# A change to a kernel

A Trainium2 kernel in raw Bass. Each change is traced through the code before it is run; then its result is given, and at the end why.

## The inputs

From the reference program:

~~~python
kernel_name = 'mk_conv_seq_d2_conv_nchw512_r2_3fd8e4'
~~~

The reference program's inputs, by name, type and shape:

~~~text
x: float32 [2, 256, 48, 48]
L0_conv_Wq: float32 [256, 256]
L0_conv_bq: float32 [256]
L0_conv_Wk: float32 [256, 256]
L0_conv_bk: float32 [256]
L0_conv_Wv: float32 [256, 256]
L0_conv_bv: float32 [256]
L0_conv_Wo: float32 [256, 256]
L0_conv_bo: float32 [256]
L0_conv_W1: float32 [1024, 256]
L0_conv_b1: float32 [1024]
L0_conv_g1: float32 [1024]
L0_conv_be1: float32 [1024]
L0_conv_W2: float32 [256, 1024]
L0_conv_b2: float32 [256]
L0_conv_g2: float32 [256]
L0_conv_be2: float32 [256]
L1_conv_g: float32 [1, 256, 1, 1]
L1_conv_w_qkv: float32 [768, 256]
L1_conv_w_out: float32 [256, 256]
L1_conv_b_out: float32 [256]
~~~

## The kernel

This version passes the check below. Parts that the changes do not touch are left out, as marked.

~~~python
from contextlib import ExitStack
import numpy as np
import concourse.bass as bass
from concourse import mybir
F32 = mybir.dt.float32
F32R = mybir.dt.float32r
I32 = mybir.dt.int32
ALU = mybir.AluOpType
ACT = mybir.ActivationFunctionType
AX = mybir.AxisListType
P = 128
B, C, N = 2, 256, 48 * 48
KC = C // P
HEADS, D = 8, 32
# ... lines 15 to 19 left out
BANK = 512
PAIR = 2 * P
PAIRS = N // PAIR
MCH = N // P
PRE = 6
PCOLS = N // PRE
PM = PCOLS // P
# ... lines 27 to 37 left out
NTG = len(TGROUPS)
def cols(start, n):
    return slice(start, start + n) if isinstance(start, int) else bass.ds(start, n)
class Tally:
    semaphore = None
def wait_alone(engine, semaphore, value):
    engine.wait_ge(semaphore, value)
    engine.sem_inc(Tally.semaphore, 1)
def constants(nc, ctx):
    sb = lambda name, shape, dt=F32: ctx.enter_context(nc.sbuf_tensor(name, shape, dt))
    k = {
        "ident": sb("ident", [P, P]),
        "ones": sb("ones", [P, P]),
        "ones_r": sb("ones_r", [P, P], F32R),
        "add_up": sb("add_up", [P, D]),
# ... lines 53 to 56 left out
    Tally.semaphore = ctx.enter_context(nc.semaphore("waits_alone"))
    with nc.Block() as block:
# ... lines 59 to 66 left out
        def _(dve):
            dve.memset(k["ones"][:, :], 1.0)
            dve.memset(k["ones_r"][:, :].bitcast(F32), 1.0)
            for quadrant in range(4):
                rows = slice(D * quadrant, D * quadrant + D)
# ... lines 72 to 74 left out
            for quadrant in range(4):
                rows = slice(D * quadrant, D * quadrant + D)
                dve.tensor_copy(k["add_up"][rows, :], k["ident"][rows, rows])
    return k
def over_steps(engine, step):
    with engine.Fori(0, HEADS) as h:
        for b in range(B):
            head = h * B + b
            with engine.Fori(0, PRE // 2) as half:
                for r in range(2):
                    step(head * PAIRS + half * 2 + r, half * 2 + r, (b + r) % 2, h, b, head)
            for i in range(PRE, PAIRS):
                step(head * PAIRS + i, i, (b + i) % 2, h, b, head)
class BankUses:
    def __init__(self, plain, preparing, before):
        self.plain, self.preparing, self.before = plain, preparing, before
        self.head = PRE * preparing + (PAIRS - PRE) * plain
    def __call__(self, head, i):
        if isinstance(i, int) and i >= PRE:
            return head * self.head + self.before + PRE * self.preparing + (i - PRE) * self.plain
        return head * self.head + self.before + i * self.preparing
def load_projections(sync, w_s, drams, h, loaded):
    for t, w in zip(w_s, drams):
# ... lines 98 to 107 stand in the diff
        self.k_raw, self.k_part = sb("k_raw", [P, PCOLS]), sb("k_part", [P, PCOLS], F32R)
        self.q_raw, self.q_part = sb("q_raw", [P, PAIR]), sb("q_part", [P, PAIR], F32R)
        self.k_stack = [sb(f"k_stack{n}", [P, N], F32R) for n in range(2)]
        self.q_stack = [sb(f"q_stack{n}", [P, PAIR], F32R) for n in range(2)]
        self.v_cols = sb("v_cols", [D, PCOLS])
        self.o_head = [sb(f"o_head{n}", [D, N]) for n in range(2)]
        self.bank = ctx.enter_context(nc.psum_tensor(name + "bank", [P, BANK], F32))
        self.x_loaded, self.bias_loaded = sem("x_loaded"), sem("bias_loaded")
        self.wq_loaded, self.wkv_loaded = sem("wq_loaded"), sem("wkv_loaded")
        self.buffers_set = sem("buffers_set")
        self.bank_filled, self.bank_kept = sem("bank_filled"), sem("bank_kept")
        self.k_stack_ready, self.q_stack_ready = sem("k_stack_ready"), sem("q_stack_ready")
        self.o_ready, self.o_stored = sem("o_ready"), sem("o_stored")
        self.pool_order = sem("pool_order")
# ... lines 122 to 124 left out
        if biases:
            sync.wait_ge(self.buffers_set, 1)
            for t, src in zip((self.bq_s, self.bk_s, self.bv_s), biases):
                for r in range(t.shape[0] // D):
                    sync.dma_start(t[D * r:D * r + D, 0:HEADS],
                                   src).then_inc(self.bias_loaded, 16)
    def load_and_store(self, sync, w_q, w_k, w_v, ao, wait_written):
        sync.sem_inc(self.o_stored, 32)
        def store(h, b):
            wait_written(h * B + b)
            sync.dma_start(ao.rearrange("(h d) n -> h d n", d=D)[h, :, b * N:b * N + N],
                           self.o_head[b][:, :]).then_inc(self.o_stored, 16)
        def per_head(h, h_next):
# ... lines 138 to 144 stand in the diff
            per_head(h, h + 1)
        per_head(HEADS - 1, HEADS - 1)
        sync.wait_ge(self.o_stored, 32 + 16 * HEAD_STEPS)
    def bank_free(self, pe, use):
        if not (isinstance(use, int) and use == 0):
            wait_alone(pe, self.bank_kept, use)
    def project(self, pe, use, out, weights, b, col, n):
        self.bank_free(pe, use)
        for kc in range(KC):
            last = pe.matmul(out, weights[:, kc, :], self.xs[:, kc, b, cols(col, n)],
                             start=kc == 0, stop=kc == KC - 1)
        last.then_inc(self.bank_filled, 1)
    def project_q(self, pe, use, b, i):
        self.project(pe, use, self.bank[:, 0:PAIR], self.wq_s, b, i * PAIR, PAIR)
    def project_k(self, pe, use, b, c):
        self.project(pe, use, self.bank[:, 0:PCOLS], self.wk_s, b, c * PCOLS, PCOLS)
    def project_v(self, pe, use, b, c):
        self.project(pe, use, self.bank[0:D, 0:PCOLS], self.wv_s, b, c * PCOLS, PCOLS)
    def turn_v(self, pe, use):
        self.bank_free(pe, use)
        for m in range(PM):
            last = pe.transpose(self.bank[:, D * m:D * m + D], self.v_cols[:, P * m:P * m + P],
                                self.cst["ident"][0:D, 0:D])
        last.then_inc(self.bank_filled, 1)
    def keep(self, act, use, out, rows, n, bias):
        wait_alone(act, self.bank_filled, use + 1)
        act.activation(out, self.bank[0:rows, 0:n], ACT.Identity, bias=bias).then_inc(self.bank_kept, 1)
    def keep_q(self, act, use, h, pairs_before):
        if not (isinstance(pairs_before, int) and pairs_before == 0):
            act.wait_ge(self.q_stack_ready, pairs_before)
        self.keep(act, use, self.q_raw[:, :], P, PAIR, self.bq_s[:, cols(h, 1)])
    def keep_k(self, act, use, h, chunks_before):
        if not (isinstance(chunks_before, int) and chunks_before == 0):
            act.wait_ge(self.k_stack_ready, chunks_before)
        self.keep(act, use, self.k_raw[:, :], P, PCOLS, self.bk_s[:, cols(h, 1)])
    def keep_v(self, act, use, h):
        self.keep(act, use, self.v_cols[:, :], D, PCOLS, self.bv_s[:, cols(h, 1)])
    def split(self, pool, raw, low, part, out, order, done):
        pool.tensor_scalar(part, raw, 0.0, low[:, 0:1], ALU.add, ALU.mult).then_inc(self.pool_order, 1)
        pool.wait_ge(self.pool_order, order)
        pool.tensor_tensor(out, raw, part.bitcast(F32), ALU.subtract).then_inc(done, 1)
    def split_k(self, pool, use, b, c, order):
        wait_alone(pool, self.bank_kept, use + 1)
        self.split(pool, self.k_raw[:, :], self.cst["k_low"], self.k_part[:, :],
                   self.k_stack[b][:, cols(c * PCOLS, PCOLS)], order, self.k_stack_ready)
    def split_q(self, pool, use, parity, order):
        wait_alone(pool, self.bank_kept, use + 1)
        self.split(pool, self.q_raw[:, :], self.cst["q_low"], self.q_part[:, :],
                   self.q_stack[parity][:, :], order, self.q_stack_ready)
def attention_top(nc, cst, xs, x, w_q, w_k, w_v, b_q, b_k, b_v, ao):
    ctx = ExitStack()
    with ctx:
# ... lines 197 to 203 stand in the diff
        probs_t = [sb(f"probs_t{n}", [P, MCH, P]) for n in range(2)]
        scratch = sb("scratch", [P, N])
        top8 = sb("top8", [P, 2, CHUNKS + 1, 8])
        cand = sb("cand", [P, 2, CAND])
        best = sb("best", [P, 2, TOPK])
        missed = sb("missed", [P, 2])
        flag, flag_t, flags = sb("flag", [P, D]), sb("flag_t", [P, D]), sb("flags", [1, P])
# ... lines 211 to 214 left out
        sums, one_by_sum = sb("sums", [P, 2]), sb("one_by_sum", [P, 2])
        diagonal = [sb(f"diagonal{n}", [P, P]) for n in range(2)]
        parts = sb("parts", [P, PAIR])
        ps_s = ctx.enter_context(nc.psum_tensor("a_ps_s", [P, 5 * BANK], F32))
        ps_t = [ctx.enter_context(nc.psum_tensor(f"a_ps_t{n}", [P, BANK], F32)) for n in range(2)]
        scores_done, scores_kept = sem("scores_done"), sem("scores_kept")
        kth_ready = sem("kth_ready")
        penalty_ready, masked_ready, probs_ready = sem("penalty_ready"), sem("masked_ready"), sem("probs_ready")
        turned, turned_kept = sem("turned"), sem("turned_kept")
        diagonal_ready = sem("diagonal_ready")
        v_projected, v_cols_kept, v_turned, v_kept = (sem("v_projected"), sem("v_cols_kept"), sem("v_turned"),
                                                      sem("v_kept"))
        tops_taken, dve_order = sem("tops_taken"), sem("dve_order")
        block = ctx.enter_context(nc.Block())
        @block.sync
        def _(sync):
            for b in range(B):
                for kc in range(KC):
                    sync.dma_start(xs[:, kc, b, :], x[b, kc * P:kc * P + P, :]).then_inc(sh.x_loaded, 16)
            sh.load_first(sync, w_q, w_k, w_v, (b_q, b_k, b_v))
            sh.load_and_store(sync, w_q, w_k, w_v, ao,
                              lambda head: sync.wait_ge(sh.bank_kept, uses(head, PAIRS)))
        @block.tensor
        def _(pe):
            def score(tile, u, parity, b, first=False):
                if not first:
                    pe.wait_ge(scores_kept, tile)
                for c, n in SCOLS:
                    last = pe.matmul(ps_s[:, c:c + n], sh.q_stack[parity][:, P * u:P * u + P],
                                     sh.k_stack[b][:, c:c + n], start=True, stop=True)
                last.then_inc(scores_done, 1)
            def turn(u, g):
                m0, n = TGROUPS[g]
                bank = ps_t[(NTG * u + g) % 2]
# ... lines 249 to 251 left out
                last.then_inc(turned, 1)
            def weigh(tile, u, g, b):
                pe.wait_ge(turned_kept, tile * NTG + g + 1)
                m0, n = TGROUPS[g]
                for m in range(m0, m0 + n):
                    rows = slice(D * (m % 4), D * (m % 4) + D)
                    last = pe.matmul(sh.bank[rows, P * u:P * u + P], v_s[b][:, m, :], probs_t[u][:, m, :],
                                     start=m < 4, stop=m + 4 >= MCH)
                return last
            pe.wait_ge(sh.x_loaded, 16 * B * KC)
            def project_v(b, c):
                for kc in range(KC):
                    last = pe.matmul(ps_t[0][0:D, 0:PCOLS], sh.wv_s[:, kc, :], xs[:, kc, b, cols(c * PCOLS, PCOLS)],
                                     start=kc == 0, stop=kc == KC - 1)
                last.then_inc(v_projected, 1)
            def turn_v(n):
                wait_alone(pe, v_cols_kept, n + 1)
                for m in range(PM):
                    last = pe.transpose(ps_t[1][:, D * m:D * m + D], sh.v_cols[:, P * m:P * m + P],
                                        cst["ident"][0:D, 0:D])
                last.then_inc(v_turned, 1)
# ... lines 273 to 281 left out
            pe.wait_ge(sh.k_stack_ready, PRE)
            for n in range(2):
                pe.wait_ge(sh.q_stack_ready, n + 1)
                for u in range(2):
                    score(2 * n + u, u, n, 0, first=n + u == 0)
            pe.wait_ge(sh.q_stack_ready, 3)
            score(4, 0, 0, 0)
            def step(pair, i, parity, h, b, head):
                use = uses(head, i)
                tail = isinstance(i, int)
# ... lines 292 to 311 left out
                for g in range(NTG):
# ... lines 313 to 315 left out
                    if g == 3:
                        if tail and i + 3 == PAIRS:
                            pe.wait_ge(sh.k_stack_ready, (head + 2) * PRE)
                        pe.wait_ge(sh.q_stack_ready, pair + 4)
# ... lines 320 to 327 left out
                last.then_inc(sh.bank_filled, 1)
                sh.bank_free(pe, use + 1)
                pe.matmul(sh.bank[0:D, 0:PAIR], cst["add_up"][:, :], parts[:, :], start=True,
                          stop=True).then_inc(sh.bank_filled, 1)
            over_steps(pe, step)
        @block.scalar
        def _(act):
            def keep_v_cols(h, n):
                wait_alone(act, v_projected, n + 1)
                act.activation(sh.v_cols[:, :], ps_t[0][0:D, 0:PCOLS], ACT.Identity,
                               bias=sh.bv_s[:, cols(h, 1)]).then_inc(v_cols_kept, 1)
            def keep_v(b, c, n):
                wait_alone(act, v_turned, n + 1)
                act.activation(v_s[b][:, cols(c * PM, PM), :],
                               ps_t[1][:, 0:PM * D].rearrange("p (m d) -> p m d", d=D),
                               ACT.Copy).then_inc(v_kept, 1)
            def keep_scores(tile, n):
                act.wait_ge(scores_done, tile + 1)
                act.activation(scores[n][:, :], ps_s[:, 0:N], ACT.Copy).then_inc(scores_kept, 1)
# ... lines 347 to 355 left out
            def exponentials(tile, u, parity):
                act.wait_ge(masked_ready, tile + 1)
                act.activation(probs[u][:, :], probs[u][:, :], ACT.Exp, scale=SCALE,
                               bias=minus_max[parity][:, u:u + 1], accum_out=sums[:, u:u + 1]
                               ).then_inc(probs_ready, 1)
            def keep_turned(tile, u, g):
                m0, n = TGROUPS[g]
                act.wait_ge(turned, tile * NTG + g + 1)
                act.activation(probs_t[u][:, m0:m0 + n, :],
                               ps_t[(NTG * u + g) % 2][:, 0:n * P].rearrange("p (m q) -> p m q", q=P),
                               ACT.Copy).then_inc(turned_kept, 1)
# ... lines 367 to 372 left out
            def step(pair, i, parity, h, b, head):
                use = uses(head, i)
                tail = isinstance(i, int)
# ... lines 376 to 397 left out
                act.wait_ge(sh.bank_filled, use + 1)
                act.activation(parts[:, :], sh.bank[:, 0:PAIR], ACT.Copy).then_inc(sh.bank_kept, 1)
                penalty(1, 1 - parity)
                wait_alone(act, sh.o_stored, 16 * (head + 1))
                wait_alone(act, sh.bank_filled, use + 2)
                act.activation(sh.o_head[b][:, cols(i * PAIR, PAIR)], sh.bank[0:D, 0:PAIR],
                               ACT.Copy).then_inc(sh.bank_kept, 1)
            over_steps(act, step)
        @block.gpsimd
        def _(pool):
# ... lines 408 to 413 left out
            def step(pair, i, parity, h, b, head):
                use = uses(head, i)
                tail = isinstance(i, int)
                splits = PRE + 3 + head * (PAIRS + PRE) + (PRE + i if tail else i * 2)
# ... lines 418 to 427 left out
        def _(dve):
# ... lines 429 to 443 left out
            def diagonals(u):
                dve.tensor_scalar(diagonal[u][:, :], cst["ident"][:, :], one_by_sum[:, u:u + 1], None,
                                  ALU.mult).then_inc(diagonal_ready, 1)
# ... lines 447 to 549 left out
def mlp(nc, cst, xs, ao, x1, w_o, b_o, w_1, b_1, g_1, be_1, w_2, b_2, g_2, be_2, g_rms):
    CW = BANK
    NCH = B * N // CW
    ctx = ExitStack()
    with ctx:
        sb = lambda name, shape, dt=F32: ctx.enter_context(nc.sbuf_tensor("m_" + name, shape, dt))
        sem = lambda name: ctx.enter_context(nc.semaphore("m_" + name))
# ... lines 557 to 570 left out
        first_ao_loaded, ao_loaded = sem("first_ao_loaded"), sem("ao_loaded")
        w1_loaded, w2_loaded, vec_loaded = sem("w1_loaded"), sem("w2_loaded"), sem("vec_loaded")
        proj_done, o_ready = sem("proj_done"), sem("o_ready")
        hid_done, hid_kept = sem("hid_done"), sem("hid_kept")
        var1_ready, dev1_ready, bn1_ready, bn_order = (sem("var1_ready"), sem("dev1_ready"), sem("bn1_ready"),
                                                       sem("bn_order"))
        relu_done, y_done, y_kept = sem("relu_done"), sem("y_done"), sem("y_kept")
        var2_ready, dev2_ready, bn2_ready = sem("var2_ready"), sem("dev2_ready"), sem("bn2_ready")
        y_scaled, x1_ready, x1_stored = sem("y_scaled"), sem("x1_ready"), sem("x1_stored")
        squares_ready, sums_done, norm_ready = sem("squares_ready"), sem("sums_done"), sem("norm_ready")
        xn_order, xn_ready = sem("xn_order"), sem("xn_ready")
# ... lines 582 to 605 left out
        def _(pe):
            def project(c):
                pe.wait_ge(o_ready, c)
# ... lines 609 to 613 left out
            def hidden(c):
                pe.wait_ge(o_ready, c + 1)
# ... lines 616 to 651 left out
        def _(act):
            act.sem_inc(hid_kept, 4)
            act.sem_inc(y_kept, KC)
            act.sem_inc(norm_ready, 1)
            act.wait_ge(vec_loaded, 16 * 8)
            with act.Fori(0, NCH) as c:
                for mt in range(MT):
                    act.wait_ge(hid_done, c * MT + mt + 1)
                    act.activation(hid[:, c, mt, :], ps_h[mt % 4][:, :], ACT.Identity,
                                   bias=vec["b_1"][:, mt:mt + 1]).then_inc(hid_kept, 1)
# ... lines 662 to 668 left out
            def keep_y(c):
                for oc in range(KC):
                    act.wait_ge(y_done, c * KC + KC)
                    act.activation(hid[:, c, oc, :], ps_o[:, oc, :], ACT.Identity,
                                   bias=vec["b_2"][:, oc:oc + 1]).then_inc(y_kept, 1)
# ... lines 674 to 693 left out
        def _(dve):
            def residual(c):
# ... lines 696 to 700 left out
                last.then_inc(o_ready, 1)
# ... lines 702 to 706 left out
            def batchnorm(blocks, stats, mean, gamma, beta, scale, shift, var_ready, dev_ready, ready, order):
# ... lines 708 to 710 left out
                dve.wait_ge(bn_order, order + 1)
                dve.tensor_scalar(mean[:, :, 1], mean[:, :, 1], BN_EPS, None, ALU.add).then_inc(var_ready, 1)
                dve.wait_ge(dev_ready, 1)
                dve.reciprocal(scale[:, :], mean[:, :, 1]).then_inc(bn_order, 1)
                dve.wait_ge(bn_order, order + 2)
                dve.tensor_tensor(scale[:, :], scale[:, :], gamma[:, :], ALU.mult).then_inc(bn_order, 1)
                dve.wait_ge(bn_order, order + 3)
                dve.tensor_tensor(shift[:, :], mean[:, :, 0], scale[:, :], ALU.mult).then_inc(bn_order, 1)
                dve.wait_ge(bn_order, order + 4)
                dve.tensor_tensor(shift[:, :], beta[:, :], shift[:, :], ALU.subtract).then_inc(ready, 1)
# ... lines 721 to 729 left out
            with dve.Fori(0, NCH) as c:
                for oc in range(KC):
                    dve.wait_ge(y_kept, c * KC + oc + 1 + KC)
                    dve.bn_stats(stats2[:, oc, cols(c * 6, 6)], hid[:, c, oc, :]).then_inc(xn_order, 1)
# ... lines 734 to 736 left out
            with dve.Fori(0, NCH) as c:
                dve.wait_ge(y_scaled, c + 1)
                dve.tensor_tensor(hid[:, c, 0:KC, :], hid[:, c, 0:KC, :], xf[:, :, cols(c * CW, CW)],
                                  ALU.add).then_inc(x1_ready, 1)
            base = NCH * KC
            with dve.Fori(0, NCH) as c:
# ... lines 743 to 746 left out
                dve.reciprocal(norm, norm).then_inc(xn_order, 1)
                dve.wait_ge(xn_order, base + c * 2 + 2)
                for kc in range(KC):
                    dve.scalar_tensor_tensor(xf[:, kc, cols(c * CW, CW)], hid[:, c, kc, :],
                                             vec["g_rms"][:, kc:kc + 1], norm, ALU.mult, ALU.mult)
            xn = xf[:, :, :]
            dve.drain()
            dve.tensor_scalar(xn, xn, float(C) ** 0.5, None, ALU.mult).then_inc(xn_ready, 1)
            dve.wait_ge(xn_ready, 1)
def attention_full(nc, cst, xs, w_q, w_k, w_v, ao):
    ctx = ExitStack()
    with ctx:
# ... lines 759 to 787 stand in the diff
                if not first:
                    pe.wait_ge(max_ready, tile)
                for c, n in SCOLS:
                    last = pe.matmul(ps_s[:, c:c + n], sh.q_stack[parity][:, P * u:P * u + P],
                                     sh.k_stack[b][:, c:c + n], start=True, stop=True)
                last.then_inc(scores_done, 1)
            def shifted(pair, g, parity, b):
                bank = ps_t[(parity + g) % 2]
                if g == 0:
                    pe.wait_ge(diagonal_ready, pair + 1)
                pe.wait_ge(expo_ready, pair * GROUPS + g + 1)
                for m in range(PER):
                    block_of_k = sh.k_stack[b][:, P * (PER * g + m):P * (PER * g + m) + P]
# ... lines 801 to 813 stand in the diff
                sh.project_v(pe, 3 * c + 1, 0, c)
                sh.turn_v(pe, 3 * c + 2)
            pe.wait_ge(sh.wq_loaded, 64)
            for n in range(2):
                sh.project_q(pe, 3 * PRE + n, 0, n)
            pe.wait_ge(sh.k_stack_ready, PRE)
# ... lines 820 to 874 stand in the diff
                               ACT.Exp, scale=SCALE).then_inc(expo_ready, 1)
            act.wait_ge(sh.buffers_set, 1)
# ... lines 877 to 961 stand in the diff
            def diagonals(pair, parity):
                dve.wait_ge(max_ready, 2 * pair + 2)
                for u in range(2):
                    last = dve.tensor_scalar(minus_max[parity][:, P * u:P * u + P], cst["ident"][:, :],
# ... lines 966 to 993 stand in the diff
    CHB = N // CW
    ctx = ExitStack()
    with ctx:
        sb = lambda name, shape, dt=F32: ctx.enter_context(nc.sbuf_tensor("o_" + name, shape, dt))
        sem = lambda name: ctx.enter_context(nc.semaphore("o_" + name))
        w, bias = sb("w", [P, KC, C]), sb("bias", [P, KC])
        a, y = sb("a", [P, KC, B * N]), sb("y", [P, KC, B * N])
        ps = ctx.enter_context(nc.psum_tensor("o_ps", [P, KC, BANK], F32))
        w_loaded, a_loaded = sem("w_loaded"), [sem(f"a_loaded{b}") for b in range(B)]
        proj_done, added, stored = sem("proj_done"), sem("added"), sem("stored")
        block = ctx.enter_context(nc.Block())
        @block.sync
        def _(sync):
            sync.dma_start(w[:, :, :], w_out.rearrange("(k p) o -> p k o", p=P)).then_inc(w_loaded, 16)
            sync.dma_start(bias[:, :], b_out).then_inc(w_loaded, 16)
            for b in range(B):
                for kc in range(KC):
                    for t, src in ((a, ao), (y, x1)):
                        sync.dma_start(t[:, kc, b * N:b * N + N],
# ... lines 1013 to 1029 stand in the diff
                                             a[:, kc, cols(c * CW + b * N, CW)], start=kc == 0, stop=kc == KC - 1)
                    last.then_inc(proj_done, 1)
        @block.vector
        def _(dve):
            dve.wait_ge(w_loaded, 32)
            for b in range(B):
                dve.wait_ge(a_loaded[b], 64)
                with dve.Fori(0, CHB) as c:
                    dve.wait_ge(proj_done, c + b * CHB + 1)
                    for oc in range(KC):
                        y_c = y[:, oc, cols(c * CW + b * N, CW)]
                        last = dve.scalar_tensor_tensor(y_c, ps[:, oc, 0:CW], bias[:, oc:oc + 1], y_c,
                                                        ALU.add, ALU.add)
                    last.then_inc(added, 1)
def build(nc, t, out, stop=None):
    ao0 = nc.dram_tensor("ao0", [C, B * N], F32).ap()
    x1 = nc.dram_tensor("x1", [C, B * N], F32).ap()
    ao1 = nc.dram_tensor("ao1", [C, B * N], F32).ap()
    ctx = ExitStack()
    with ctx:
        xs = ctx.enter_context(nc.sbuf_tensor("xs", [P, KC, B, N], F32))
        cst = constants(nc, ctx)
# ... lines 1052 to 1058 left out
def per_partition(v, rows=P):
# ... lines 1060 to 1087 left out
~~~

## The check

Each version is built for the chip and then run in the instruction-level simulator with its race detector on. The run must end, and the outputs must be finite and agree with the reference within bounds. A version can fail by a data race, a semaphore race, a deadlock, NaN or inf, wrong values, a read of memory that it has not written, or a refusal by the build. The simulator fills memory that was never written with NaN and refuses most reads of bytes that still belong to an earlier tile. The race detector takes semaphore waits and drains, with what follows from them, as order. Queue order serves between TensorE's matmuls and transposes, except in the row-tile case below; on another engine it does not order a compute instruction's write after an earlier compute instruction's read, whatever the distance. It also counts as data races, when nothing orders them, two engines on one PSUM bank and 32-partition quadrant, reads included; two matmuls from different row tiles of one tiling mode into one bank and quadrant; and two Pool instructions in which different Q7 cores both read or both write the same 16 partitions, the cores being counted from each operand's start partition. A wait on an engine's compute instruction covers its earlier compute instructions. Most reads of SBUF or PSUM bytes last written under another tensor's name are refused, padding included.

## Change 1, to the kernel above

~~~diff
--- before.py
+++ after.py
@@ -98,10 +98,10 @@
         for r in range(t.shape[2] // D):
             sync.dma_start(t[:, :, D * r:D * r + D], w[h]).then_inc(loaded, 16)
 class Shared:
-    def __init__(self, nc, ctx, cst, xs, name, ahead, uses):
+    def __init__(self, nc, ctx, cst, xs, name, ahead, uses, q_use):
         sb = lambda n, shape, dt=F32: ctx.enter_context(nc.sbuf_tensor(name + n, shape, dt))
         sem = lambda n: ctx.enter_context(nc.semaphore(name + n))
-        self.cst, self.xs, self.uses = cst, xs, uses
+        self.cst, self.xs, self.uses, self.q_use = cst, xs, uses, q_use
         self.ahead = ahead
         self.wq_s, self.wk_s, self.wv_s = sb("wq", [P, KC, 4 * D]), sb("wk", [P, KC, 4 * D]), sb("wv", [P, KC, D])
         self.bq_s, self.bk_s, self.bv_s = sb("bq", [P, HEADS + 1]), sb("bk", [P, HEADS + 1]), sb("bv", [D, HEADS + 1])
@@ -138,7 +138,7 @@
             sync.wait_ge(self.bank_filled, self.uses(h * B, PRE))
             load_projections(sync, (self.wk_s, self.wv_s), (w_k, w_v), h_next, self.wkv_loaded)
             store(h, 0)
-            sync.wait_ge(self.bank_filled, self.uses(h * B + 1, PAIRS - self.ahead - 1) + 1)
+            sync.wait_ge(self.bank_filled, self.uses(h * B + 1, PAIRS - self.ahead - 1) + self.q_use + 1)
             load_projections(sync, (self.wq_s,), (w_q,), h_next, self.wq_loaded)
             store(h, 1)
         with sync.Fori(0, HEADS - 1) as h:
@@ -197,7 +197,7 @@
         sb = lambda name, shape, dt=F32: ctx.enter_context(nc.sbuf_tensor("a_" + name, shape, dt))
         sem = lambda name: ctx.enter_context(nc.semaphore("a_" + name))
         uses = BankUses(plain=3, preparing=4, before=PRE + 3)
-        sh = Shared(nc, ctx, cst, xs, "a_", 3, uses)
+        sh = Shared(nc, ctx, cst, xs, "a_", 3, uses, 0)
         v_s = [sb(f"v{n}", [P, MCH, D]) for n in range(2)]
         scores = [sb(f"scores{n}", [P, N]) for n in range(4)]
         probs = [sb(f"probs{n}", [P, N]) for n in range(2)]
@@ -759,29 +759,30 @@
         sb = lambda name, shape, dt=F32: ctx.enter_context(nc.sbuf_tensor("b_" + name, shape, dt))
         sem = lambda name: ctx.enter_context(nc.semaphore("b_" + name))
         GROUPS, PER = MCH // 2, 2
-        uses = BankUses(plain=2, preparing=5, before=3 * PRE + 2)
-        sh = Shared(nc, ctx, cst, xs, "b_", 2, uses)
-        v_raw = sb("v_raw", [P, PM, D])
-        v_stack = [sb(f"v_stack{n}", [P, MCH, 3 * D], F32R) for n in range(2)]
+        ADDED_BY_POOL = 5
+        uses = BankUses(plain=3, preparing=6, before=3 * PRE + 3)
+        sh = Shared(nc, ctx, cst, xs, "b_", 3, uses, 2)
+        v_s = [sb(f"v{n}", [P, MCH, D]) for n in range(2)]
         expo = [sb(f"expo{n}", [P, MCH, PAIR]) for n in range(2)]
-        high, low = sb("high", [P, MCH, PAIR], F32R), sb("low", [P, MCH, PAIR], F32R)
+        pool_sum = [sb(f"pool_sum{n}", [P, PER, PAIR]) for n in range(2)]
+        dve_sum = [sb(f"dve_sum{n}", [P, PER, PAIR]) for n in range(2)]
         row_max = sb("row_max", [P, 2])
         minus_max = [sb(f"minus_max{n}", [P, PAIR], F32R) for n in range(2)]
-        av_high, av_low, av_sum = sb("av_high", [D, PAIR]), sb("av_low", [D, PAIR]), sb("av_sum", [D, PAIR])
-        rden = sb("rden", [D, PAIR])
+        parts = sb("parts", [P, 2, PAIR])
+        whole = sb("whole", [D, 2, PAIR])
+        one_by_sum = sb("one_by_sum", [D, PAIR])
         ps_s = ctx.enter_context(nc.psum_tensor("b_ps_s", [P, 5 * BANK], F32))
         ps_t = [ctx.enter_context(nc.psum_tensor(f"b_ps_t{n}", [P, PER, PAIR], F32)) for n in range(2)]
         scores_done, max_ready, diagonal_ready = sem("scores_done"), sem("max_ready"), sem("diagonal_ready")
         shifted_done, expo_ready = sem("shifted_done"), sem("expo_ready")
-        high_ready, low_ready = sem("high_ready"), sem("low_ready")
-        v_split = sem("v_split")
-        rden_ready = sem("rden_ready")
+        pool_added, dve_added = sem("pool_added"), sem("dve_added")
+        one_by_sum_ready = sem("one_by_sum_ready")
         block = ctx.enter_context(nc.Block())
         @block.sync
         def _(sync):
             sh.load_first(sync, w_q, w_k, w_v, None)
             sh.load_and_store(sync, w_q, w_k, w_v, ao,
-                              lambda head: sync.wait_ge(sh.o_ready, (head + 1) * PAIRS))
+                              lambda head: sync.wait_ge(sh.o_ready, (head + 1) * PAIRS + 1))
         @block.tensor
         def _(pe):
             def score(tile, u, parity, b, first=False):
@@ -801,13 +802,22 @@
                     pe.matmul(bank[:, m, :], cst["ones_r"][:, :], minus_max[parity][:, :], start=True, stop=False)
                     last = pe.matmul(bank[:, m, :], block_of_k, sh.q_stack[parity][:, :], start=False, stop=True)
                 last.then_inc(shifted_done, 1)
-            def weigh(pair, g, b):
-                pe.wait_ge(low_ready, pair * GROUPS + g + 1)
-                for m in range(PER * g, PER * g + PER):
-                    for part in (high, low):
-                        last = pe.matmul(sh.bank[0:3 * D, 0:PAIR], v_stack[b][:, m, :], part[:, m, :],
-                                         start=m == 0 and part is high, stop=m == MCH - 1 and part is low)
-                return last
+            def weigh(pair, groups, parity, b):
+                for g in groups:
+                    pe.wait_ge(expo_ready, pair * GROUPS + g + 3)
+                    for m in range(PER * g, PER * g + PER):
+                        rows = slice(D * (m % 4), D * (m % 4) + D)
+                        pe.matmul(sh.bank[rows, 0:PAIR], v_s[b][:, m, :], expo[parity][:, m, :],
+                                  start=m < 4, stop=m + 4 >= MCH)
+            def add_up_keys(pair, parity):
+                pe.wait_ge(pool_added, (pair + 1) * (ADDED_BY_POOL - 1))
+                pe.wait_ge(dve_added, (pair + 1) * (GROUPS - ADDED_BY_POOL - 1))
+                for n, t in enumerate((pool_sum[parity], dve_sum[parity])):
+                    for m in range(PER):
+                        quadrant = PER * n + m
+                        last = pe.matmul(sh.bank[D * quadrant:D * quadrant + D, PAIR:2 * PAIR],
+                                         cst["ones"][:, 0:D], t[:, m, :], start=True, stop=True)
+                last.then_inc(sh.bank_filled, 1)
             pe.wait_ge(sh.wkv_loaded, 80)
             for c in range(PRE):
                 sh.project_k(pe, 3 * c, 0, c)
@@ -820,55 +830,63 @@
             pe.wait_ge(sh.q_stack_ready, 1)
             for u in range(2):
                 score(u, u, 0, 0, first=u == 0)
-            for g in range(2):
+            sh.project_q(pe, 3 * PRE + 2, 0, 2)
+            pe.wait_ge(sh.q_stack_ready, 2)
+            for g in range(GROUPS):
                 shifted(0, g, 0, 0)
+                if g in (1, 5):
+                    score(2 + g // 5, g // 5, 1, 0)
             def step(pair, i, parity, h, b, head):
                 use = uses(head, i)
                 tail = isinstance(i, int)
-                last_step = tail and i == PAIRS - 1
-                next_b = 1 - b if last_step else b
+                b_1 = 1 - b if tail and i + 1 >= PAIRS else b
+                b_2 = 1 - b if tail and i + 2 >= PAIRS else b
+                next_shifted = lambda g: shifted(pair + 1, g, 1 - parity, b_1)
+                sh.bank_free(pe, use)
+                weigh(pair, range(0, 3), parity, b)
+                next_shifted(0)
+                weigh(pair, range(3, 6), parity, b)
+                next_shifted(1)
+                weigh(pair, range(6, 9), parity, b)
+                add_up_keys(pair, parity)
                 if tail and i + 2 == PAIRS:
+                    pe.wait_ge(sh.k_stack_ready, (head + 2) * PRE)
+                pe.wait_ge(sh.q_stack_ready, pair + 3)
+                score(2 * pair + 4, 0, parity, b_2)
+                next_shifted(2)
+                sh.bank_free(pe, use + 1)
+                pe.matmul(sh.bank[0:D, :], cst["add_up"][:, :], parts[:, :, :], start=True,
+                          stop=True).then_inc(sh.bank_filled, 1)
+                next_shifted(3)
+                if tail and i + 3 == PAIRS:
                     pe.wait_ge(sh.wq_loaded, 64 * (h + b + 1))
-                if tail and i + 2 >= PAIRS:
-                    sh.project_q(pe, use, 1 - b, i + 2 - PAIRS)
+                if tail and i + 3 >= PAIRS:
+                    sh.project_q(pe, use + 2, 1 - b, i + 3 - PAIRS)
                 else:
-                    sh.project_q(pe, use, b, i + 2)
-                shifted(pair, 2, parity, b)
-                if last_step:
-                    pe.wait_ge(sh.k_stack_ready, (head + 2) * PRE)
-                pe.wait_ge(sh.q_stack_ready, pair + 2)
-                score(2 * pair + 2, 0, 1 - parity, next_b)
-                shifted(pair, 3, parity, b)
+                    sh.project_q(pe, use + 2, b, i + 3)
+                next_shifted(4)
+                score(2 * pair + 5, 1, parity, b_2)
                 if not tail:
                     pe.wait_ge(sh.wkv_loaded, 80 * (h + b + 1))
-                    sh.project_k(pe, use + 1, 1 - b, i)
-                shifted(pair, 4, parity, b)
-                if not tail:
-                    sh.project_v(pe, use + 2, 1 - b, i)
-                shifted(pair, 5, parity, b)
-                if not tail:
-                    sh.turn_v(pe, use + 3)
-                score(2 * pair + 3, 1, 1 - parity, next_b)
-                sh.bank_free(pe, use + 1 if tail else use + 4)
-                pe.wait_ge(v_split, (head + 1) * PRE)
-                weigh(pair, 0, b)
-                for g in range(6, GROUPS):
-                    shifted(pair, g, parity, b)
-                    weigh(pair, 2 * g - 11, b)
-                    weigh(pair, 2 * g - 10, b)
-                for g in range(2):
-                    shifted(pair + 1, g, 1 - parity, next_b)
-                weigh(pair, 7, b)
-                weigh(pair, 8, b).then_inc(sh.bank_filled, 1)
+                    sh.project_k(pe, use + 3, 1 - b, i)
+                next_shifted(5)
+                if not tail:
+                    sh.project_v(pe, use + 4, 1 - b, i)
+                next_shifted(6)
+                if not tail:
+                    sh.turn_v(pe, use + 5)
+                next_shifted(7)
+                next_shifted(8)
             over_steps(pe, step)
         @block.scalar
         def _(act):
             act.sem_inc(expo_ready, 2)
+            act.sem_inc(sh.o_ready, 1)
             def keep_turned_v(use, b, c):
                 wait_alone(act, sh.bank_filled, use + 1)
-                turned = sh.bank[:, 0:PM * D].rearrange("p (m d) -> p m d", d=D)
-                act.activation(v_stack[b][:, cols(c * PM, PM), 0:D], turned, ACT.Copy)
-                act.activation(v_raw[:, :, :], turned, ACT.Copy).then_inc(sh.bank_kept, 1)
+                act.activation(v_s[b][:, cols(c * PM, PM), :],
+                               sh.bank[:, 0:PM * D].rearrange("p (m d) -> p m d", d=D),
+                               ACT.Copy).then_inc(sh.bank_kept, 1)
             def exponentials(pair, g, parity):
                 act.wait_ge(shifted_done, pair * GROUPS + g + 1)
                 act.activation(expo[parity][:, PER * g:PER * g + PER, :], ps_t[(parity + g) % 2][:, :, :],
@@ -877,85 +895,74 @@
             for c in range(PRE):
                 sh.keep_k(act, 3 * c, 0, c)
                 sh.keep_v(act, 3 * c + 1, 0)
-                if c:
-                    act.wait_ge(v_split, c)
                 keep_turned_v(3 * c + 2, 0, c)
-            for n in range(2):
+            for n in range(3):
                 sh.keep_q(act, 3 * PRE + n, 0, n)
-            for g in range(2):
+            for g in range(GROUPS):
                 exponentials(0, g, 0)
             def step(pair, i, parity, h, b, head):
                 use = uses(head, i)
                 tail = isinstance(i, int)
-                sh.keep_q(act, use, h + b if tail and i + 2 >= PAIRS else h, pair + 2)
-                exponentials(pair, 2, parity)
-                exponentials(pair, 3, parity)
-                if not tail:
-                    sh.keep_k(act, use + 1, h + b, (head + 1) * PRE + i)
-                exponentials(pair, 4, parity)
-                if not tail:
-                    sh.keep_v(act, use + 2, h + b)
-                exponentials(pair, 5, parity)
-                if not tail:
-                    act.wait_ge(v_split, (head + 1) * PRE + i)
-                    keep_turned_v(use + 3, 1 - b, i)
-                for g in range(6, GROUPS):
-                    exponentials(pair, g, parity)
-                for g in range(2):
-                    exponentials(pair + 1, g, 1 - parity)
-                act.wait_ge(sh.o_ready, pair)
-                act.wait_ge(sh.bank_filled, (use + 1 if tail else use + 4) + 1)
-                for n, t in enumerate((av_high, av_low, av_sum)):
-                    last = act.activation(t[:, :], sh.bank[D * n:D * n + D, 0:PAIR], ACT.Copy)
-                last.then_inc(sh.bank_kept, 1)
+                next_exponentials = lambda g: exponentials(pair + 1, g, 1 - parity)
+                next_exponentials(0)
+                next_exponentials(1)
+                act.wait_ge(sh.bank_filled, use + 1)
+                act.activation(parts[:, :, :], sh.bank[:, :], ACT.Copy).then_inc(sh.bank_kept, 1)
+                next_exponentials(2)
+                act.wait_ge(sh.o_ready, pair + 1)
+                act.wait_ge(sh.bank_filled, use + 2)
+                act.activation(whole[:, :, :], sh.bank[0:D, :], ACT.Copy).then_inc(sh.bank_kept, 1)
+                next_exponentials(3)
+                sh.keep_q(act, use + 2, h + b if tail and i + 3 >= PAIRS else h, pair + 3)
+                next_exponentials(4)
+                if not tail:
+                    sh.keep_k(act, use + 3, h + b, (head + 1) * PRE + i)
+                next_exponentials(5)
+                if not tail:
+                    sh.keep_v(act, use + 4, h + b)
+                next_exponentials(6)
+                if not tail:
+                    keep_turned_v(use + 5, 1 - b, i)
+                next_exponentials(7)
+                next_exponentials(8)
             over_steps(act, step)
+        def add_groups(engine, added, total, pair, groups, parity):
+            block_of = lambda g: expo[parity][:, PER * g:PER * g + PER, :]
+            for n, g in enumerate(groups[1:]):
+                engine.wait_ge(expo_ready, pair * GROUPS + g + 3)
+                if n:
+                    engine.wait_ge(added, pair * (len(groups) - 1) + n)
+                engine.tensor_tensor(total[parity][:, :, :], total[parity][:, :, :] if n else block_of(groups[0]),
+                                     block_of(g), ALU.add).then_inc(added, 1)
         @block.gpsimd
         def _(pool):
-            def split_v(use, b, c):
-                wait_alone(pool, sh.bank_kept, use + 1)
-                v_high = v_stack[b][:, cols(c * PM, PM), 0:D]
-                pool.tensor_tensor(v_stack[b][:, cols(c * PM, PM), D:2 * D], v_raw[:, :, :],
-                                   v_high.bitcast(F32), ALU.subtract).then_inc(v_split, 1)
-            def low_part(pair, g, parity):
-                pool.wait_ge(high_ready, pair * GROUPS + g + 1)
-                blocks = slice(PER * g, PER * g + PER)
-                pool.tensor_tensor(low[:, blocks, :], expo[parity][:, blocks, :], high[:, blocks, :].bitcast(F32),
-                                   ALU.subtract).then_inc(low_ready, 1)
+            def add_up(pair, parity):
+                add_groups(pool, pool_added, pool_sum, pair, range(ADDED_BY_POOL), parity)
             for c in range(PRE):
                 sh.split_k(pool, 3 * c, 0, c, c + 1)
-                split_v(3 * c + 2, 0, c)
             for n in range(2):
                 sh.split_q(pool, 3 * PRE + n, n, PRE + n + 1)
+            add_up(0, 0)
+            pool.wait_ge(shifted_done, GROUPS)
+            sh.split_q(pool, 3 * PRE + 2, 0, PRE + 3)
             def step(pair, i, parity, h, b, head):
                 use = uses(head, i)
                 tail = isinstance(i, int)
-                order = PRE + 2 + head * (2 * PAIRS + PRE) + (PRE + i * 2 if tail else i * 3)
-                for g in range(4):
-                    low_part(pair, g, parity)
-                if not tail:
-                    sh.split_k(pool, use + 1, 1 - b, i, order + 1)
-                for g in range(4, 6):
-                    low_part(pair, g, parity)
-                if not tail:
-                    split_v(use + 3, 1 - b, i)
-                    order = order + 1
-                for g in range(6, GROUPS):
-                    low_part(pair, g, parity)
-                pool.wait_ge(shifted_done, pair * GROUPS + GROUPS)
-                sh.split_q(pool, use, parity, order + 1)
-                pool.wait_ge(rden_ready, pair + 1)
-                pool.tensor_tensor(av_high[:, :], av_high[:, :], av_low[:, :], ALU.add).then_inc(sh.pool_order, 1)
-                pool.wait_ge(sh.pool_order, order + 2)
+                splits = PRE + 3 + head * (PAIRS + PRE) + (PRE + i if tail else i * 2)
+                add_up(pair + 1, 1 - parity)
+                pool.wait_ge(one_by_sum_ready, pair + 1)
                 pool.wait_ge(sh.o_stored, 16 * (head + 1))
-                pool.tensor_tensor(sh.o_head[b][:, cols(i * PAIR, PAIR)], av_high[:, :], rden[:, :],
+                pool.tensor_tensor(sh.o_head[b][:, cols(i * PAIR, PAIR)], whole[:, 0, :], one_by_sum[:, :],
                                    ALU.mult).then_inc(sh.o_ready, 1)
+                if not tail:
+                    sh.split_k(pool, use + 3, 1 - b, i, splits + 1)
+                pool.wait_ge(shifted_done, (pair + 2) * GROUPS)
+                sh.split_q(pool, use + 2, 1 - parity, splits + (1 if tail else 2))
             over_steps(pool, step)
         @block.vector
         def _(dve):
-            def high_part(pair, g, parity):
-                dve.wait_ge(expo_ready, pair * GROUPS + g + 3)
-                blocks = slice(PER * g, PER * g + PER)
-                dve.tensor_copy(high[:, blocks, :], expo[parity][:, blocks, :]).then_inc(high_ready, 1)
+            def add_up(pair, parity):
+                add_groups(dve, dve_added, dve_sum, pair, range(ADDED_BY_POOL, GROUPS), parity)
             def maximum(tile, u):
                 dve.wait_ge(scores_done, tile + 1)
                 dve.tensor_reduce(row_max[:, u:u + 1], ps_s[:, 0:N], AX.X, ALU.max).then_inc(max_ready, 1)
@@ -966,28 +973,21 @@
                                              row_max[:, u:u + 1], -1.0, ALU.mult, ALU.mult)
                 last.then_inc(diagonal_ready, 1)
             for t in (sh.bq_s, sh.bk_s, sh.bv_s):
-                dve.memset(t[:, :], 0.0)
-            for t in v_stack:
-                last = dve.memset(t[:, :, 2 * D:3 * D].bitcast(F32), 1.0)
+                last = dve.memset(t[:, :], 0.0)
             last.then_inc(sh.buffers_set, 1)
-            for u in range(2):
-                maximum(u, u)
-            diagonals(0, 0)
+            for pair in range(2):
+                for u in range(2):
+                    maximum(2 * pair + u, u)
+                diagonals(pair, pair)
+            add_up(0, 0)
             def step(pair, i, parity, h, b, head):
                 use = uses(head, i)
-                tail = isinstance(i, int)
-                dve.wait_ge(sh.bank_filled, use)
-                for g in range(3):
-                    high_part(pair, g, parity)
-                maximum(2 * pair + 2, 0)
-                for g in range(3, 6):
-                    high_part(pair, g, parity)
-                maximum(2 * pair + 3, 1)
-                diagonals(pair + 1, 1 - parity)
-                for g in range(6, GROUPS):
-                    high_part(pair, g, parity)
-                dve.wait_ge(sh.bank_kept, (use + 1 if tail else use + 4) + 1)
-                dve.reciprocal(rden[:, :], av_sum[:, :]).then_inc(rden_ready, 1)
+                maximum(2 * pair + 4, 0)
+                wait_alone(dve, sh.bank_kept, use + 2)
+                dve.reciprocal(one_by_sum[:, :], whole[:, 1, :]).then_inc(one_by_sum_ready, 1)
+                maximum(2 * pair + 5, 1)
+                diagonals(pair + 2, parity)
+                add_up(pair + 1, 1 - parity)
             over_steps(dve, step)
 def output(nc, xs, ao, x1, w_out, b_out, out):
     CW = N // PRE
@@ -1013,17 +1013,18 @@
                                        src[kc * P:kc * P + P, b * N:b * N + N]).then_inc(a_loaded[b], 16)
             for b in range(B):
                 with sync.Fori(0, CHB) as c:
-                    sync.wait_ge(added, c + b * CHB + 1)
+                    sync.wait_ge(added, c + b * CHB + 2)
                     sync.dma_start(out[b].rearrange("(k p) n -> p k n", p=P)[:, :, cols(c * CW, CW)],
                                    y[:, :, cols(c * CW + b * N, CW)]).then_inc(stored, 16)
             sync.wait_ge(stored, 16 * B * CHB)
         @block.tensor
         def _(pe):
+            pe.sem_inc(added, 1)
             pe.wait_ge(w_loaded, 32)
             for b in range(B):
                 pe.wait_ge(a_loaded[b], 64)
                 with pe.Fori(0, CHB) as c:
-                    pe.wait_ge(added, c + b * CHB)
+                    pe.wait_ge(added, c + b * CHB + 1)
                     for oc in range(KC):
                         for kc in range(KC):
                             last = pe.matmul(ps[:, oc, 0:CW], w[:, kc, P * oc:P * oc + P],
~~~

### Trace

1. Hunks in order.
- `Shared.__init__`: new argument `q_use`.
- `per_head`: the `bank_filled` wait before the Wq reload gains `+ self.q_use`.
- `attention_top`: passes `q_use=0`.
- `attention_full` buffers: `BankUses(3, 6, 21)`, ahead 3, `q_use` 2; new `v_s`, `pool_sum`, `dve_sum`, `parts`, `whole`, `one_by_sum`; new semaphores `pool_added`, `dve_added`, `one_by_sum_ready`; store wait on `o_ready` +1.
- PE: `weigh` into four quadrants of `sh.bank`, `add_up_keys`, an `add_up` matmul over 512 columns, new prologue and step order.
- ACT: seeds `o_ready` with 1; copies to `v_s`, `parts`, `whole`.
- Pool/DVE: `add_groups`, final multiply, reciprocal, `split_q` one pair further ahead.
- `output`: `added` seeded by PE, both waits +1.

2. Constants: PAIRS=9, MCH=18, GROUPS=9, PM=3, uses per head 6·6+3·3=45. The prologue has 18 k/v uses and q uses 18, 19, 20, so 21 matches `before`. Step uses: +0 weigh and sums, +1 add_up, +2 q, +3 k, +4 v, +5 turn. ACT keeps them in the same order.

3. Sync waits. `uses(2h,6)`: for h=0, 21+36=57 fills, which includes the last k/v projection of step 5. Wq: `uses(1,5)+2+1` = 45+21+30+3 = 99 covers use 98, the last q projection with head-0 weights (i=5 projects block 8). PE needs `wq_loaded >= 64*(h+b+1)` at i=6 of b=1; sync first does `store(h,0)`, needing `o_ready >= 10` (seed plus 9 pairs), reached earlier. For `attention_top` the value is unchanged.

4. Can the prologue lock? PE `project_q(20)` needs `bank_kept>=20`; ACT `keep_q(20)` needs `q_stack_ready>=2`, given by Pool's first two splits. Pool then runs `add_up(0,0)` (`expo_ready>=` 4..7), waits `shifted_done>=9`, splits q 20 into `q_stack[0]`. `shifted(0,g)` needs `expo_ready>=g+1` with seed 2, and `diagonal_ready>=1`. `score(2)` needs `max_ready>=2`, `score(3)` needs 3; DVE supplies both before `add_up`. No cycle. The `q_stack[0]` overwrite follows `shifted_done>=9`, which covers PE's reads.

5. `expo[1-parity]` overwrite. ACT `exponentials(p+1,g)` overwrites what pair p-1 read. It waits `shifted_done` of `next_shifted(g)` in step p, which PE issues after `weigh(p-1)` and after `add_up_keys(p-1)` with its waits `pool_added>=4p`, `dve_added>=3p`. All three readers are covered. Adds per pair: Pool 4, DVE 3, matching those counts; the inner waits, `pair*4+n` on Pool and `pair*3+n` on DVE, chain the accumulation. The first add reads `groups[0]`, covered by the wait on the later group.

6. `pool_sum`/`dve_sum[1-parity]` overwrite in step p against PE's read in step p-1: the adder waits `expo_ready` for pair p+1, which follows `next_shifted` of step p, issued after `add_up_keys(p-1)`. Ordered through PE's later increment.

7. `sh.bank`, use+0. `weigh` uses `start=m<4`, one group per quadrant, columns 0:256, K=128 so one row tile. `add_up_keys` then starts at columns 256:512. The Trainium skill, PSUM — Partial Sum Buffer, states that a start clears bits and not data, so finished sums survive as long as no accumulation follows; m=17 is issued before `add_up_keys`. All four quadrants of both halves are written before ACT reads at `bank_filled>=use+1`. `ones[:,0:D]` is written in `constants`.

8. `parts`, `whole`, shapes. `parts[:, :, :]` is [128,2,256] against `sh.bank[:, :]` [128,512], same element count; whether the builder requires equal shapes is not shown. `parts` write in step p+1 follows `bank_filled`, covering the add_up matmul of step p. `whole` write waits `o_ready>=pair+1`, that is Pool's multiply of pair-1, which itself waited on `one_by_sum_ready`, so DVE's read is covered too. The reciprocal waits `bank_kept>=use+2`, after that ACT write, so it follows Pool's earlier read of `one_by_sum`. Values: `add_up` sums four quadrants, giving numerator and denominator on 32 rows.

9. Scores and maxima. `score(2p+4)` waits `max_ready>=2p+4`. `maximum(2p+4,0)` overwrites `row_max[:,0]`, read by `diagonals(p+1)` on DVE. It waits `scores_done>=2p+5`; PE issued that score after `next_shifted(0)`, which waited `diagonal_ready>=p+2`. Covered in the steps. In the prologue `maximum(2,0)` follows `score(2)`, after `shifted(0,0)` waiting `diagonal_ready>=1`. Covered.

10. `minus_max[parity]` overwrite by `diagonals(p+2)`: readers are `shifted(p,·)`, issued in step p-1. DVE has waited `scores_done>=2p+6`, later on PE. Prologue `diagonals(1,1)` writes a fresh buffer.

11. `q_stack`. `split_q` in step p writes `q_stack[1-parity]` (pair p+3) after `shifted_done>=(p+2)*9`, covering `shifted(p+1,·)` and scores of p+1. PE step p+1 waits `q_stack_ready>=p+4` before its score. `keep_q` in step p waits `q_stack_ready>=p+3`, produced in Pool step p-1. `q_part` rewrite against the previous subtract: the `bank_kept>=use+3` wait follows `keep_q`, which waited on that count. Parity: `(b+i)%2` alternates across heads, since 9 is odd.

12. Deadlock in a step? Pool `add_up(p+1)` needs expo groups up to 4. ACT before `next_exponentials(4)` needs `o_ready>=p+1` (Pool step p-1) and `q_stack_ready>=p+3` (Pool step p-1). PE `score(2p+5)` needs `maximum(2p+4)`, first in DVE's step. DVE's step p-1 ends on expo group 8 of pair p, from ACT step p-1. `keep_k` needs `k_stack_ready>=(head+1)*6+i`, from Pool step p-1. `splits` counts: 6+3 initial, 2 per preparing step, 15 per head; consistent. No cycle.

13. K and V of the other batch. `k_stack[1-b]` chunk 0 is written in step 0 after `bank_kept>=use+4`. Its last old readers are `shifted` of the previous head's pair 8, issued in its step 7; covered through `bank_filled`. PE reads new K at i=7 after `k_stack_ready>=(head+2)*6`. `v_s[1-b]` old readers are `weigh` in the previous step 8, before the fill ACT waits on. The new `v_s` is read after `bank_free(use)`; for pair 0 that is `bank_kept>=21`. The removed `v_split` waits guarded only removed buffers.

14. Last trip, pair 143. Pair 144's shift, exponentials and adds, and scores for pair 145, use batch 0 K prepared in head 15 with bias column h+b=8, inside HEADS+1. Sync loads again for `per_head(7,7)`, so `wq_loaded>=576` and `wkv_loaded>=720` are met. The `o_head` write waits `o_stored>=16*(head+1)`; a store of head t needs all multiplies of head t, so counts do not mix.

15. Semaphore seeds. ACT increments `o_ready` first. Pool's first increment follows `one_by_sum_ready`, hence `bank_kept` from ACT engine instructions issued after the seed. PE's `added` seed precedes matmuls that DVE waits on via `proj_done`. In `output`, PE waits 1 at c=0 (its own seed), sync waits 2 for the first add. ACT's `o_ready>=1` for pair 0 is met by its own seed. Every wait value maps to one increment.

16. Space. Removed `high`, `low` (36 KiB) and `v_stack` (13.5 KiB); added about 18 KiB. PSUM stays 1+5+2 banks.

17. Weighing. No unordered access, count mismatch or cycle appeared. The riskiest new access is the `expo` overwrite against Pool and DVE adders, closed by `pe.wait_ge(pool_added, ...)` and `pe.wait_ge(dve_added, ...)` in `add_up_keys` ahead of the later shifts. Remaining risks are the mixed-rank operands of step 8 at build time and the seeds of step 15. The forecast is a pass.

Verdict before the run: it passes the check (chance of passing: 72 in 100).

### Result

The version failed with a semaphore race.

~~~text
SemaphoreRace: Pool (I-10830) waits for semaphore $166 b_o_stored >= 64, which can be met by SP (I-6145) (incremented it to 64) and also by SP (I-6124) (incremented it to 80): on hardware the wait may pass after either.
~~~

## Trying a fix

`o_stored` starts at 32, so 64 needs the stores of heads 0 and 1; 80 adds head 2. Pool waits for 64 in head 3, before overwriting `o_head[1]`. SP issues store 2 once `o_ready` reaches 28, given by Pool's last multiply of head 2, before that wait; nothing there makes store 1 land first. Store 2's increment can therefore stand in for store 1's. Step 14 missed this. The change moved the multiply ahead of `split_k`; formerly the wait came behind PE's `wkv_loaded` wait on loads queued after store 1, which likely supplied the order. Each store must follow the previous store's completion. A wait in `store` ensures that for every head and also serves `attention_top`, leaving Pool's new order alone.

~~~diff
--- before.py
+++ after.py
@@ -132,4 +132,5 @@
         sync.sem_inc(self.o_stored, 32)
         def store(h, b):
+            sync.wait_ge(self.o_stored, (h * B + b) * 16 + 32)
             wait_written(h * B + b)
             sync.dma_start(ao.rearrange("(h d) n -> h d n", d=D)[h, :, b * N:b * N + N],
~~~

Before store t, SP now waits for 32 + 16t: the seed and stores 0 to t-1. Store 2 is issued after 64 is reached, so 80 follows the increments that Pool counted. SP's own wait has no later store outstanding. It cannot lock, since the awaited stores are already issued. The added wait changes no count or space. The main risk is another race in the rewritten attention that this message hid; a pass is more likely. Chance of passing: 80 in 100.

The patched version passed the check.

The pass confirms the cause: with store t issued only after the first t stores have landed, Pool's count is unambiguous. The patched version was not run on a chip. It cures the fault, but gives up overlap between consecutive stores, in `attention_top` too. "Each store must follow the previous store's completion" is too strong: an uncounted increment is also safe when it is ordered after Pool's wait, and the first kernel passes without the added wait. Moving the multiply back behind `split_k` would likely serve (not run); the "likely" order there leans on the DMA queue, not on left-out lines.

## Why change 1 failed

The Trainium skill, DMA: Bandwidth & Descriptors, gives the rule: two DMAs in flight on one semaphore mix their counts, engine by engine. An uncounted increment is safe when ordered after the wait or after the increments that it counted. Strongly ordered semaphore writes likely let the `wkv_loaded` loads vouch for the earlier store before the change. A chip could overwrite `o_head[1]` mid-store, though only if that store lagged by a whole head (not run).

The trace in hindsight. Step 14 went wrong: "a store of head t needs all multiplies of head t, so counts do not mix." That orders each store's issue after Pool's writes. It says nothing about the previous store's completion. The step never ran the numbers for `o_stored` at head 3.

The diff also shows the Pool wait moving from after `sh.split_k` to before it, and PE's `wkv_loaded` wait moving to after the step's second score. No step listed what had stood before that wait.

Step 15's "Every wait value maps to one increment" is false for `o_stored`; it checked only the seeds of `o_ready` and `added`. Step 17's "No unordered access, count mismatch or cycle appeared" falls with it. The counts 57, 99, 576 and 720 and the space totals recount correctly. The patched version passed, so no second fault showed behind the first.

To carry over. When a change reorders an engine's step around a wait on a semaphore that several DMAs increment, compute which DMAs can be in flight at that value, and what orders each uncounted increment after the wait or after the increments that the wait counts, or which earlier wait already vouches for the counted increments. An unchanged wait line may have relied on a neighbouring wait that has since moved behind it.
